# A change to a kernel

A Trainium2 kernel in Tile for eight cores. Each change is traced through the code before it is run; then its result is given, and at the end why.

## The inputs

From the reference program:

~~~python
kernel_name = 'mk_hybrid_d1_jaxref_r4_0f8b5d'
~~~

The reference program's inputs, by name, type and shape, before any split over the cores:

~~~text
L0_attn_a_x: bfloat16 [1, 2048, 512]
L0_attn_a_q_kernel: bfloat16 [512, 512]
L0_attn_a_k_kernel: bfloat16 [512, 128]
L0_attn_a_v_kernel: bfloat16 [512, 128]
L0_attn_a_out_kernel: bfloat16 [512, 512]
L0_attn_b_W_in: bfloat16 [512, 2096]
L0_attn_b_conv_w: bfloat16 [1056, 4]
L0_attn_b_conv_b: bfloat16 [1056]
L0_attn_b_A_log: bfloat16 [16]
L0_attn_b_D_skip: bfloat16 [16]
L0_attn_b_dt_bias: bfloat16 [16]
L0_attn_b_norm_w: bfloat16 [1024]
L0_attn_b_W_out: bfloat16 [1024, 512]
L0_ffn_gate_w: bfloat16 [1408, 512]
L0_ffn_up_w: bfloat16 [1408, 512]
L0_ffn_down_w: bfloat16 [512, 1408]
L0_ffn_gate_s: bfloat16 [1408]
L0_ffn_up_s: bfloat16 [1408]
L0_ffn_down_s: bfloat16 [512]
~~~

## The kernel

This version passes the check below. Parts that the changes do not touch are left out, as marked.

~~~python
import numpy as np
import concourse.bass as bass
from concourse import mybir
BF = mybir.dt.bfloat16
F32 = mybir.dt.float32
I32 = mybir.dt.int32
AF = mybir.ActivationFunctionType
ALU = mybir.AluOpType
AX = mybir.AxisListType
ALLCORES = ("core_a", "core_b", "hbm")
GRP = [list(range(8))]
NI = 11
def input_shard_spec():
    return {"L0_attn_a_x": (None, ALLCORES, None)}
def _tables():
    import ml_dtypes
    p = np.arange(128)
    ident = np.eye(128)
    t1 = (p[:, None] > p[None, :]).astype(np.float32)
    t2 = (p[:, None] <= p[None, :]).astype(np.float32)
    bd = ((p[:, None] // 16) == (np.arange(512)[None, :] // 64)).astype(np.float32)
    ones = np.ones((128, 128))
# ... lines 23 to 38 left out
def kernel(tc, ins, outs):
    nc = tc.nc
    V, S, T, G = nc.vector, nc.scalar, nc.tensor, nc.gpsimd
# ... lines 42 to 49 left out
    with ExitStack() as es:
        P = es.enter_context(tc.sbuf_pool(name="pp", bufs=1))
        W = es.enter_context(tc.sbuf_pool(name="ww", bufs=2))
        def pt(shape, dt, name):
            return P.tile(shape, dt, name=name)
        def wt(shape, dt, name, bufs=None):
            return W.tile(shape, dt, name=name, tag=name, **({} if bufs is None else {"bufs": bufs}))
        P0P = tc.sbuf_pool(name="p0s", bufs=1)
        P0 = P0P.__enter__()
        def w0(shape, dt, name):
            return P0.tile(shape, dt, name=name, tag=name, bufs=2)
        def p0t(shape, dt, name):
            return P0.tile(shape, dt, name=name)
# ... lines 63 to 69 left out
        ident = cst[:, 0:128]
        T1 = cst[:, 128:256]
        T2 = cst[:, 256:384]
        ones = cst[:, 384:512]
        bdm = cst[:, 512:1024]
        wqkv = p0t([128, 4, 768], BF, "wqkv")
# ... lines 76 to 101 left out
        nw = pt([128, 8], BF, "nw")
        with nc.allow_non_contiguous_dma(reason="small parameter loads"):
            for a in range(2):
                o = pid * 128 + 384 * a
# ... lines 106 to 112 left out
            nc.sync.dma_start(out=cw[:], in_=ins["L0_attn_b_conv_w"][0:1024, :].rearrange("(k p) w -> p k w", p=128))
            nc.sync.dma_start(out=cwB[:], in_=ins["L0_attn_b_conv_w"][1024:1040, :].unsqueeze(0).to_broadcast([8, 16, 4]))
            nc.sync.dma_start(out=cwC[:], in_=ins["L0_attn_b_conv_w"][1040:1056, :].unsqueeze(0).to_broadcast([8, 16, 4]))
            nc.sync.dma_start(out=cbr[:], in_=ins["L0_attn_b_conv_b"].rearrange("(o c) -> o c", o=1))
            nc.sync.dma_start(out=dtb[:], in_=ins["L0_attn_b_dt_bias"].rearrange("(o c) -> o c", o=1))
            nc.sync.dma_start(
                out=alog[:], in_=ins["L0_attn_b_A_log"].rearrange("(o c) -> o c", o=1).to_broadcast([128, 16])
            )
            for e in range(2):
                nc.sync.dma_start(
                    out=dsk[64 * e : 64 * e + 64, :],
                    in_=ins["L0_attn_b_D_skip"].rearrange("(k e) -> e k", e=2)[e : e + 1, :].to_broadcast([64, 8]),
                )
            nc.sync.dma_start(out=nw[:], in_=ins["L0_attn_b_norm_w"].rearrange("(k p) -> p k", p=128))
        eps = pt([128, 2], F32, "eps")
        V.memset(eps[:, 0:1], 1e-5)
        V.memset(eps[:, 1:2], 1e-6)
        def rsq_act(var, n, scale, eps_col, name):
            l = wt([128, n], F32, name + "_l")
            S.activation(l[:], var, AF.Ln, bias=eps[:, eps_col : eps_col + 1], scale=scale)
            r = wt([128, n], F32, name + "_r")
            S.activation(r[:], l[:], AF.Exp, scale=-0.5)
            return r
        def rsq_newton(var, eps_v, name):
            v = wt([128, 1], F32, name + "_v")
            V.tensor_scalar(v[:], var, eps_v, None, op0=ALU.add)
            yi = wt([128, 1], I32, name + "_i")
            V.tensor_scalar(yi[:], v[:].bitcast(I32), 1, None, op0=ALU.logical_shift_right)
            y = wt([128, 1], F32, name + "_y0")
            V.tensor_scalar(y[:].bitcast(I32), yi[:], -1, 1597463007, op0=ALU.mult, op1=ALU.add)
            hv = wt([128, 1], F32, name + "_hv")
            V.tensor_scalar(hv[:], v[:], -0.5, None, op0=ALU.mult)
            for it in range(3):
                a = wt([128, 1], F32, f"{name}_a{it}")
                V.scalar_tensor_tensor(a[:], y[:], hv[:], y[:], op0=ALU.mult, op1=ALU.mult)
                y2 = wt([128, 1], F32, f"{name}_y{it + 1}")
                V.scalar_tensor_tensor(y2[:], a[:], 1.5, y[:], op0=ALU.add, op1=ALU.mult)
                y = y2
            return y
        def layernorm_gen(src, dst, bank, fast=False, wait=0):
            st = wt([128, 6], F32, "bst")
# ... lines 154 to 162 left out
            for _ in range(wait):
                yield
            tp = bank(BF)
            for k in range(4):
                T.transpose(tp[:, 128 * k : 128 * k + 128], xn[:, 128 * k : 128 * k + 128], ident)
            V.tensor_copy(dst, tp[:, 0:512].rearrange("p (k t) -> p k t", k=4))
        def layernorm_T(src, dst, bank, fast=False):
            for _ in layernorm_gen(src, dst, bank, fast):
                pass
        def rsq(var, scale, eps_col, name):
            return rsq_act(var, 1, scale, eps_col, name)
        KVW = 256 + 2 * 136
        send = p0t([128, KVW], BF, "send")
        vsend = send[:, 256:KVW].rearrange("p (c g d) -> p c g d", c=2, g=4)
        V.memset(send[:, 256:KVW], 1.0)
        kv = pt([128, 8, KVW], BF, "kv")
        qT = pt([128, 2, 2, 4, 128], BF, "qT")
        PSA = tc.psum_pool(name="pa", bufs=1)
        pa = PSA.__enter__()
        def sptile():
            return pa.tile([128, 2, 512], F32, name="sp", tag="sp", bufs=3)
        def mbank(dt=F32):
            if dt == F32:
                return pa.tile([128, 512], F32, name="mb", tag="mb")
            return pa.tile([128, 1024], BF, name="mb16", tag="mb")
        with tc.manual_schedule(engines={mybir.EngineType.PE, mybir.EngineType.Activation}):
# ... lines 189 to 191 left out
            V.memset(wz[:], 0.0)
            wm = mbank()
            for _ in range(10):
                T.matmul(wm[:], lhsT=wz[:, 0:128], rhs=wz[:], start=True, stop=True)
            pk = spa[:, 0, :].rearrange("p (h c) -> p h c", h=2)
            pkt = spa[:, 1, :]
            pq = [spc[:, h, :] for h in range(2)]
            tps = [spb[:, h, :].bitcast(BF) for h in range(2)]
            lns = [layernorm_gen(xt[:, h, :], xnT1[:, h], lambda dt, h=h: tps[h], fast=True, wait=1) for h in range(2)]
            for h in range(2):
                next(lns[h])
# ... lines 203 to 216 left out
            kb = P0.tile([128, 2, 4, 2, 16], BF, name="kb")
            V.tensor_copy(kb[:].rearrange("p h g b c -> p h (g b c)"), pk[:, :, 0:128])
            kr = P0.tile([128, 2, 64], BF, name="kr")
            V.tensor_tensor(kr[:], rope[:], rk[:].unsqueeze(2).to_broadcast([128, 2, 64]), op=ALU.mult)
            ka = P0.tile([128, 2, 4, 32], BF, name="ka")
            kbb = P0.tile([128, 2, 4, 2, 16], BF, name="kbb")
            V.tensor_tensor(ka[:], kb[:].rearrange("p h g b c -> p h g (b c)"), kr[:, :, 0:32].unsqueeze(2).to_broadcast([128, 2, 4, 32]), op=ALU.mult)
            for e in range(2):
                V.tensor_tensor(kbb[:, :, :, e, :], kb[:, :, :, 1 - e, :], kr[:, :, 32 + 16 * e : 48 + 16 * e].unsqueeze(2).to_broadcast([128, 2, 4, 16]), op=ALU.mult)
            kf = P0.tile([128, 2, 128], BF, name="kf")
            V.tensor_tensor(kf[:].rearrange("p h c -> p (h c)"), ka[:].rearrange("p h g d -> p (h g d)"), kbb[:].rearrange("p h g b c -> p (h g b c)"), op=ALU.add)
            for h in range(2):
                S.activation(vsend[:, h, :, 0:32], pk[:, h, 128:256].rearrange("p (g d) -> p g d", g=4), AF.Copy)
            for h in range(2):
                for u in range(2):
                    T.matmul(
                        pkt[64 * h : 64 * h + 64, 128 * u : 128 * u + 128],
                        lhsT=kf[:, h, 64 * u : 64 * u + 64],
                        rhs=ident,
                        start=True,
                        stop=True,
                        tile_position=(0, 64 * h),
                        skip_group_check=True,
                    )
            V.tensor_copy(send[:, 0:256], pkt[:, 0:256])
            with tc.collective(replica_groups=GRP, shared_outs=[kv[:]], sems=1) as cc:
                (rs,) = cc.sems
                inc = cc.remote_dma_broadcast_einops(kv[:], send[:], remote_sem=rs, repeat="R p c -> S p R c")
                cc.wait_inc(rs, inc, acquire=[kv[:]])
            with nc.allow_non_contiguous_dma(reason="weight loads"):
                for w_, src in (
                    (wo, ins["L0_attn_a_out_kernel"].rearrange("(k p) n -> p k n", p=128)),
                    (win, ins["L0_attn_b_W_in"].rearrange("(k p) n -> p k n", p=128)),
                    (wout, ins["L0_attn_b_W_out"].rearrange("(k p) n -> p k n", p=128)),
                ):
                    G.tensor_copy(w_[0:1, 0, 0:1], kv[0:1, 0, 0:1])
                    nc.sync.dma_start(out=w_[:], in_=src)
            def q_start(h):
                sq = w0([128, 512], BF, "sqq")
                S.activation(sq[:], pq[h], AF.Square, accum_out=ssq[:, h : h + 1])
                rq = rsq_act(ssq[:, h : h + 1], 1, 1.0 / 512, 1, "rmsq")
                b = w0([128, 16, 2, 16], BF, "bq")
                S.activation(b[:].rearrange("p a b c -> p (a b c)"), pq[h], AF.Copy)
                return b, rq
            def q_finish(h, b, rq):
                rr = w0([128, 64], BF, "rrq")
                V.tensor_scalar(rr[:], rope[:, h, :], rq[:], None, op0=ALU.mult)
                a = w0([128, 16, 32], BF, "aq")
                bb = w0([128, 16, 2, 16], BF, "bbq")
                V.tensor_tensor(a[:], b[:].rearrange("p a b c -> p a (b c)"), rr[:, 0:32].unsqueeze(1).to_broadcast([128, 16, 32]), op=ALU.mult)
                for e in range(2):
                    V.tensor_tensor(bb[:, :, e, :], b[:, :, 1 - e, :], rr[:, 32 + 16 * e : 48 + 16 * e].unsqueeze(1).to_broadcast([128, 16, 16]), op=ALU.mult)
                f = pt([128, 2, 4, 2, 32], BF, f"fq{h}")
                for u in range(2):
                    V.tensor_tensor(
                        f[:, u].rearrange("p j e d -> p e j d"),
                        a[:].rearrange("p (u e j) d -> p u e j d", u=2, e=2)[:, u],
                        bb[:].rearrange("p (u e j) b c -> p u e j (b c)", u=2, e=2)[:, u],
                        op=ALU.add,
                    )
                yield
                for u in range(2):
                    pt_ = mbank()
                    for j in range(4):
                        for c in range(2):
                            T.matmul(
                                pt_[64 * c : 64 * c + 64, 128 * j : 128 * j + 128],
                                lhsT=f[:, u, j].rearrange("p e d -> p (e d)"),
                                rhs=ident,
                                start=True,
                                stop=True,
                                tile_position=(0, 64 * c),
                                skip_group_check=True,
                            )
                    V.tensor_copy(qT[:, h, u].rearrange("p j t -> p (j t)"), pt_[:])
                    yield
            q0 = q_start(0)
            for k in range(4):
                T.matmul(pq[1], lhsT=xnT1[:, 1, k, :], rhs=wqkv[:, k, 0:512], start=(k == 0), stop=(k == 3))
            for _ in q_finish(0, *q0):
                pass
            q1 = q_finish(1, *q_start(1))
            next(q1)
            S.preload_act_table_set("exp_and_others")
        f32s = pt([128, 64], F32, "f32s")
        def f32copy(off, src, n):
            V.tensor_copy(f32s[:, off : off + n], src)
            return f32s[:, off : off + n]
        P0P.__exit__(None, None, None)
        LATE = es.enter_context(tc.sbuf_pool(name="late", bufs=1, reuse_waits="tile"))
        def lt_(shape, dt, name):
            return LATE.tile(shape, dt, name=name)
        diag = lt_([128, 8, 4, 128], BF, "diag")
        wsend = diag[:].rearrange("p k w t -> p (k w t)")[:, 0:3072].rearrange("p (a n c) -> p a n c", a=2, n=3)
        WA = [pt([128, 8, 3, 512], BF, f"WA{a}") for a in range(2)]
        def weights():
            gsf = f32copy(0, gs[:], 2)
            usf = f32copy(2, us[:], 2)
            dsf = f32copy(4, dsc[:], 4)
            for a in range(2):
                V.tensor_scalar(gw[:, a, :], gw[:, a, :], gsf[:, a : a + 1], None, op0=ALU.mult)
                V.tensor_scalar(uw[:, a, :], uw[:, a, :], usf[:, a : a + 1], None, op0=ALU.mult)
                for k in range(4):
                    V.tensor_scalar(dw[:, a, k, :], dw[:, a, k, :], dsf[:, k : k + 1], None, op0=ALU.mult)
                yield
                tp = mbank(BF)
                for k in range(4):
                    T.transpose(tp[:, 128 * k : 128 * k + 128], gw[:, a, 128 * k : 128 * k + 128], ident)
                    T.transpose(tp[:, 512 + 128 * k : 640 + 128 * k], uw[:, a, 128 * k : 128 * k + 128], ident)
                V.tensor_copy(wsend[:, a, 0:2, :].rearrange("p n c -> p (n c)"), tp[:])
                yield
                tp = mbank(BF)
                for k in range(4):
                    T.transpose(tp[:, 128 * k : 128 * k + 128], dw[:, a, k, :], ident)
                V.tensor_copy(wsend[:, a, 2, :], tp[:, 0:512])
                yield
                with tc.collective(replica_groups=GRP, shared_outs=[WA[a][:]], sems=1) as cc:
                    (rs,) = cc.sems
                    ov = WA[a][:].rearrange("p r n c -> p r (n c)")
                    inc = cc.remote_dma_broadcast_einops(ov, wsend[:, a].rearrange("p n c -> p (n c)"), remote_sem=rs, repeat="R p c -> S p R c")
                    cc.wait_inc(rs, inc, acquire=[WA[a][:]])
        def unit(n):
            return (0, n) if n < 8 else (1, n - 3)
        def gT(k, n):
            a, r = unit(n)
            return WA[a][:, r, 0, 128 * k : 128 * k + 128]
        def uT(k, n):
            a, r = unit(n)
            return WA[a][:, r, 1, 128 * k : 128 * k + 128]
        def dT(n):
            a, r = unit(n)
            return WA[a][:, r, 2, :]
        encT = pt([128, 2, 4, 128], BF, "encT")
        SC = float(1.0 / np.sqrt(np.float32(32.0)))
        pending = []
        cur = [mbank]
        def anybank(dt=F32):
            return cur[0](dt)
        def attention():
            def scores(h, u, r):
                sp = [sptile() for _ in range(2)]
                for c in range(2):
                    for e in range(2):
                        o = 64 * c + 32 * e
                        T.matmul(
                            sp[c][:, e, :],
                            lhsT=kv[o : o + 32, r, 128 * u : 128 * u + 128],
                            rhs=qT[o : o + 32, h, u].rearrange("p j t -> p (j t)"),
                            start=True,
                            stop=True,
                            tile_position=(o, 0),
                        )
                return sp
            steps = [(h, u, r) for h in range(2) for u in range(2) for r in range(8)]
            nxt = scores(*steps[0])
            for i, (h, u, r) in enumerate(steps):
                sp = nxt
                if r == 0:
                    acc = pa.tile([128, 8, 34], F32, name="acc", tag="acc")
                prs = []
                for c in range(2):
                    pr = wt([128, 2, 512], BF, "pr", bufs=4)
                    S.activation(pr[:], sp[c][:], AF.Exp, scale=SC)
                    prs.append(pr)
                if i + 1 < len(steps):
                    nxt = scores(*steps[i + 1])
                def pv(c, prs=prs, acc=acc, u=u, r=r):
                    for e in range(2):
                        for j in range(4):
                            o = 256 + 136 * c + 34 * (2 * u + e)
                            T.matmul(
                                acc[:, 4 * e + j, 0:33],
                                lhsT=prs[c][:, e, 128 * j : 128 * j + 128],
                                rhs=kv[:, r, o : o + 33],
                                start=(r == 0 and c == 0 and e == 0 and j == 0),
                                stop=(r == 7 and c == 1 and e == 1 and j == 3),
                                skip_group_check=True,
                            )
                pv(0)
                yield
                pv(1)
                if r == 7:
                    rcp = wt([128, 8], F32, "rcp")
                    V.reciprocal(rcp[:], acc[:, :, 32])
                    enc = wt([128, 8, 32], BF, "enc")
                    V.tensor_tensor(enc[:], acc[:, :, 0:32], rcp[:].unsqueeze(2).to_broadcast([128, 8, 32]), op=ALU.mult)
                    def finish(enc=enc, u=u, h=h):
                        tp = anybank(BF)
                        ev = enc[:].rearrange("p a b -> p (a b)")
                        for e in range(2):
                            T.transpose(tp[:, 128 * e : 128 * e + 128], ev[:, 128 * e : 128 * e + 128], ident)
                        V.tensor_copy(encT[:, h, 2 * u : 2 * u + 2, :], tp[:, 0:256].rearrange("p (e t) -> p e t", e=2))
                    pending.append(finish)
        A = pt([128, 16], F32, "A")
        winBC = pt([128, 4, 2, 8, 16], BF, "winBC")
        cbz = pt([128, 1280], BF, "cbz")
        dtz = pt([128, 16], BF, "dtz")
        diagB = lt_([128, 4, 128], BF, "diagB")
        diagC = lt_([128, 4, 128], BF, "diagC")
        diagD = lt_([128, 8, 128], BF, "diagD")
        zs = lt_([128, 8, 256], BF, "zs")
        xpre = lt_([128, 10, 259], BF, "xpre")
        cwf = pt([128, 40], F32, "cwf")
        bwz = lt_([128, 2, 2, 8, 128], BF, "bwz")
        def weights_b():
            G.memset(cbz[:], 0.0)
            G.memset(dtz[:], 0.0)
            G.tensor_copy(cbz[0:1, 0:1024], cbr[:, 0:1024])
            G.tensor_copy(dtz[0:1, :], dtb[:])
            for m in range(2):
                o = 2048 + 16 * m
                G.tensor_copy(winBC[:, :, m], win[:, :, o : o + 16].unsqueeze(2).to_broadcast([128, 4, 8, 16]))
                o = 1024 + 16 * m
                G.tensor_copy(
                    cbz[0:1, 1024 + 128 * m : 1152 + 128 * m].rearrange("p (a b) -> p a b", a=8),
                    cbr[:, o : o + 16].unsqueeze(1).to_broadcast([1, 8, 16]),
                )
            for c in range(2):
                G.memset(bwz[:, c], 0.0)
            yield
            G.tensor_copy(cwf[:, 0:32], cw[:].rearrange("p k w -> p (k w)"))
            G.tensor_copy(cwf[:, 32:36], cwB[:])
            G.tensor_copy(cwf[:, 36:40], cwC[:])
            for k in range(8):
                for w in range(4):
                    G.tensor_scalar(diag[:, k, w, :], ident, cwf[:, 4 * k + w : 4 * k + w + 1], None, op0=ALU.mult)
                yield
            for w in range(4):
                G.tensor_scalar(diagB[:, w, :], ident, cwf[:, 32 + w : 33 + w], None, op0=ALU.mult)
                G.tensor_scalar(diagC[:, w, :], ident, cwf[:, 36 + w : 37 + w], None, op0=ALU.mult)
            G.tensor_copy(f32s[:, 26:34], dsk[:])
            G.tensor_copy(f32s[:, 34:42], nw[:])
            dskf, nwf = f32s[:, 26:34], f32s[:, 34:42]
            yield
            for k in range(8):
                G.tensor_scalar(diagD[:, k, :], ident, dskf[:, k : k + 1], None, op0=ALU.mult)
                G.tensor_scalar(wout[:, k, :], wout[:, k, :], nwf[:, k : k + 1], None, op0=ALU.mult)
                yield
            al = wt([128, 16], F32, "al")
            G.tensor_scalar(al[:], alog[:], 87.0, None, op0=ALU.min)
            ae = wt([128, 16], F32, "ae")
            S.activation(ae[:], al[:], AF.Exp)
            G.tensor_scalar(A[:], ae[:], -1.0, None, op0=ALU.mult)
            yield
        x3 = x1
        xn3T = pt([128, 4, 259], BF, "xn3T")
        def ffn(xin, h, xout, bank, tanh=False, fast=False, ship=None):
            xT = wt([128, 4, 128], BF, "fxT")
            yield from layernorm_gen(xin, xT[:], bank, fast=fast, wait=3 if tanh else 0)
            yield
            if not tanh and ship is None:
                S.preload_act_table_set("silu_and_others")
            hid = wt([128, NI, 128], BF, "hid")
            sg = wt([128, NI, 128], BF, "sg", bufs=1)
            step = 3 if tanh else 4
            for n0 in range(0, NI, step):
# ... lines 473 to 480 left out
                if tanh:
                    gb = wt([128, 384], BF, "gb")
                    V.tensor_copy(gb[:, 0:w], pg[:, 0:w])
                    yield
                    th = wt([128, 384], BF, "th")
                    S.activation(th[:, 0:w], gb[:, 0:w], AF.Tanh, scale=0.5)
                    hg_ = wt([128, 384], BF, "hgt")
                    V.tensor_scalar(hg_[:, 0:w], th[:, 0:w], 0.5, 0.5, op0=ALU.mult, op1=ALU.add)
                    V.tensor_tensor(sgv, hg_[:, 0:w], gb[:, 0:w], op=ALU.mult)
                else:
# ... lines 491 to 496 left out
                V.tensor_tensor(hid[:, n0:n1, :].rearrange("p n t -> p (n t)"), sgv, pu[:, 0:w], op=ALU.mult)
                yield
            if not tanh and ship is None:
                S.preload_act_table_set("natural_log_exp_and_others")
            if tanh:
                yield "down"
            if ship is not None:
                for a in (0, 256):
                    po = bank()
                    for n in range(NI):
                        T.matmul(po[:, 0:256], lhsT=hid[:, n, :], rhs=dT(n)[:, a : a + 256], start=(n == 0), stop=(n == NI - 1))
                    V.tensor_tensor(xout[:, a : a + 256], xin[:, a : a + 256], po[:, 0:256], op=ALU.add)
                    ship(a, a + 256)
                return
            po = bank()
            for n in range(NI):
                T.matmul(po[:], lhsT=hid[:, n, :], rhs=dT(n), start=(n == 0), stop=(n == NI - 1))
                if tanh and n % 3 == 2:
                    yield True
            if tanh:
                yield "add"
            V.tensor_tensor(xout, xin, po[:], op=ALU.add)
            yield
        def chain1(h, bank, tanh=False):
            po = bank()
            for j in range(4):
                T.matmul(po[:], lhsT=encT[:, h, j, :], rhs=wo[:, j, :], start=(j == 0), stop=(j == 3))
                if tanh and j == 1:
                    yield True
            V.tensor_tensor(x1[:, h, :], xt[:, h, :], po[:], op=ALU.add)
            yield
            yield from ffn(x1[:, h, :], h, x2[:, h, :], bank, tanh=tanh, fast=not tanh)
            yield from layernorm_gen(x2[:, h, :], xn3T[:, :, 3 + 128 * h : 131 + 128 * h], bank, fast=not tanh, wait=3 if tanh else 0)
            yield
        def run(gen):
            for _ in gen:
                pass
        actorder = es.enter_context(tc.manual_schedule(engines={mybir.EngineType.Activation}))
        with tc.manual_schedule(engines={mybir.EngineType.PE}):
            holding = state = False
            def first_side():
                yield from q1
                yield from weights()
            side = first_side()
            for i, _ in enumerate(attention()):
                if not holding:
                    while pending:
                        pending.pop(0)()
                if i == 13:
                    run(side)
                    run(weights_b())
                if i == 17:
                    side = chain1(0, anybank, tanh=True)
                if i != 16 and not (state == "down" and i > 27):
                    state = next(side, False)
                    if state == "down" and i <= 27:
                        state = next(side, False)
                    holding = state is True
        PSA.__exit__(None, None, None)
        PSB = tc.psum_pool(name="pb", bufs=8)
        pb = PSB.__enter__()
        def bank(dt=F32):
            if dt == F32:
                return pb.tile([128, 512], F32, name="xb", tag="xb")
            return pb.tile([128, 1024], BF, name="xb16", tag="xb")
        cur[0] = bank
        def warm(n):
            wmt = bank()
            for _ in range(n):
                T.matmul(wmt[:], lhsT=ident, rhs=cst[:, 0:512], start=True, stop=True)
        def ln_xn(src, newton=False):
            st = wt([128, 6], F32, "bst")
            V.bn_stats(st[:], src)
            mv = wt([128, 2], F32, "bmv")
            V.bn_aggr(mv[:], st[:])
            r = rsq_newton(mv[:, 1:2], 1e-5, "lnn") if newton else rsq_act(mv[:, 1:2], 1, 1.0, 0, "lnr")
            xn = wt([128, 512], BF, "xn")
            V.tensor_scalar(xn[:], src, mv[:, 0:1], r[:], op0=ALU.subtract, op1=ALU.mult)
            return xn
        def ln_T(xn, dst):
            tp = bank(BF)
            for k in range(4):
                T.transpose(tp[:, 128 * k : 128 * k + 128], xn[:, 128 * k : 128 * k + 128], ident)
            V.tensor_copy(dst, tp[:, 0:512].rearrange("p (k t) -> p k t", k=4))
        def gates(xT, hid, n0):
            n1 = min(NI, n0 + 4)
            w = (n1 - n0) * 128
            pg, pu = bank(), bank()
            for wT, pp in ((gT, pg), (uT, pu)):
                for n in range(n0, n1):
                    o = 128 * (n - n0)
                    for k in range(4):
                        T.matmul(pp[:, o : o + 128], lhsT=wT(k, n), rhs=xT[:, k, :], start=(k == 0), stop=(k == 3))
            sg = wt([128, 512], BF, "sgt")
            S.activation(sg[:, 0:w], pg[:, 0:w], AF.Silu)
            V.tensor_tensor(hid[:, n0:n1, :].rearrange("p n t -> p (n t)"), sg[:, 0:w], pu[:, 0:w], op=ALU.mult)
        with tc.manual_schedule(engines={mybir.EngineType.PE}):
            while pending:
                pending.pop(0)()
            S.preload_act_table_set("natural_log_exp_and_others")
            hs = pt([128, 4, 3], BF, "hs")
            hg = pt([128, 9, 12], BF, "hg")
            V.memset(hg[:, 0, :], 0.0)
            xs = lt_([128, 10, 256], BF, "xs")
            xdt = lt_([128, 2, 1024], BF, "xdt")
            xT_ = lt_([128, 2, 1024], BF, "xT_")
            dtA = pt([128, 2, 16], BF, "dtA")
            dtR = pt([128, 2, 16, 16], BF, "dtR")
            ecum = pt([128, 2, 2, 128], BF, "ecum")
            cp = pt([128, 2, 2, 128], BF, "cp")
            tot = pt([128, 2, 2], F32, "tot")
            etot = pt([128, 2, 2], F32, "etot")
            S0 = pt([128, 2, 2, 64], F32, "S0")
            Mt = kv[:].rearrange("p r c -> p (r c)")[:, 0:4096].rearrange("p (c h t) -> p c h t", c=2, h=16)
            gath = win[:].rearrange("p k n -> p (k n)")[:, 0:8192].rearrange("p (r n c) -> p r n c", r=8, n=2)
            osend = encT[:].rearrange("p h k t -> p h (k t)")
            Hb = qT[:].rearrange("p h u j t -> p h u (j t)")
            def inx(h, q, eng):
                c0 = 3 + 128 * h
                px = bank()
                nm = 4 if q < 2 else 2
                for m in range(nm):
                    for k in range(4):
                        if q < 2:
                            o = 1024 + 128 * (4 * q + m)
                            lt = win[:, k, o : o + 128]
                        else:
                            lt = winBC[:, k, m].rearrange("p a b -> p (a b)")
                        T.matmul(px[:, 128 * m : 128 * m + 128], lhsT=lt, rhs=xn3T[:, k, c0 : c0 + 128], start=(k == 0), stop=(k == 3))
                dst = xpre[:, 4 * q : 4 * q + nm, c0 : c0 + 128]
                src = px[:, 0 : 128 * nm].rearrange("p (m t) -> p m t", m=nm)
                if eng is V:
                    V.tensor_copy(dst, src)
                else:
                    return lambda: S.activation(dst, src, AF.Copy)
            def inz(h, q):
                c0 = 3 + 128 * h
                pz = bank()
                for m in range(4):
                    n = 4 * q + m
                    for k in range(4):
                        T.matmul(pz[:, 128 * m : 128 * m + 128], lhsT=win[:, k, 128 * n : 128 * n + 128], rhs=xn3T[:, k, c0 : c0 + 128], start=(k == 0), stop=(k == 3))
                return lambda: S.activation(zs[:, 4 * q : 4 * q + 4, 128 * h : 128 * h + 128], pz[:].rearrange("p (m t) -> p m t", m=4), AF.Silu)
            def conv(h, q):
                t0 = 128 * h
                pc = bank()
                nm = 4 if q < 2 else 2
                for i in range(nm):
                    m = 4 * q + i
                    o = 128 * i
                    for w in range(4):
                        dg = diag[:, m, w, :] if m < 8 else (diagB if m == 8 else diagC)[:, w, :]
                        T.matmul(pc[:, o : o + 128], lhsT=dg, rhs=xpre[:, m, t0 + w : t0 + w + 128], start=(w == 0), stop=False)
                    T.matmul(pc[:, o : o + 128], lhsT=cbz[:, 128 * m : 128 * m + 128], rhs=ones, start=False, stop=True)
                return lambda: S.activation(xs[:, 4 * q : 4 * q + nm, t0 : t0 + 128], pc[:, 0 : 128 * nm].rearrange("p (m t) -> p m t", m=nm), AF.Silu)
            po = bank()
            for j in range(4):
                T.matmul(po[:], lhsT=encT[:, 1, j, :], rhs=wo[:, j, :], start=(j == 0), stop=(j == 3))
            V.tensor_tensor(x1[:, 1, :], xt[:, 1, :], po[:], op=ALU.add)
            xn2 = ln_xn(x1[:, 1, :])
            S.preload_act_table_set("silu_and_others")
            while True:
                state = next(side, None)
                if state == "add":
                    break
            fx = wt([128, 4, 128], BF, "fxT")
# ... lines 663 to 665 left out
            gates(fx, hid, 0)
            xn3a = ln_xn(x2[:, 0, :], newton=True)
            gates(fx, hid, 4)
            ln_T(xn3a, xn3T[:, :, 3:131])
# ... lines 670 to 672 left out
            for n in range(NI):
                T.matmul(po[:], lhsT=hid[:, n, :], rhs=dT(n), start=(n == 0), stop=(n == NI - 1))
            V.tensor_tensor(x2[:, 1, :], x1[:, 1, :], po[:], op=ALU.add)
            xn3b = ln_xn(x2[:, 1, :])
            evs = [inx(0, q, S) for q in (2, 0, 1)]
# ... lines 678 to 680 left out
            V.tensor_copy(hs[:], xn3T[:, :, 256:259])
            with tc.collective(replica_groups=GRP, shared_outs=[hg[:, 1:9, :]], sems=1) as cc:
                (rs,) = cc.sems
                inc = cc.remote_dma_broadcast_einops(hg[:, 1:9, :], hs[:].rearrange("p k t -> p (k t)"), remote_sem=rs, repeat="R p c -> S p R c")
                cc.wait_inc(rs, inc, acquire=[hg[:, 1:9, :]])
            pd = bank()
            for c in range(2):
                for k in range(4):
                    T.matmul(pd[:, 16 * c : 16 * c + 16], lhsT=xn3T[:, k, 3 + 128 * c : 131 + 128 * c], rhs=win[:, k, 2080:2096], start=(k == 0), stop=False)
                T.matmul(pd[:, 16 * c : 16 * c + 16], lhsT=ones, rhs=dtz[:], start=False, stop=True)
            ab = wt([128, 32], F32, "ab")
            mx = wt([128, 32], F32, "mx")
            V.tensor_scalar(mx[:], pd[:, 0:32], 0.0, None, op0=ALU.max)
            V.scalar_tensor_tensor(ab[:], pd[:, 0:32], 0.0, mx[:], op0=ALU.min, op1=ALU.subtract)
            e1 = wt([128, 32], F32, "e1")
            S.activation(e1[:], ab[:], AF.Exp)
            l1 = wt([128, 32], F32, "l1")
            S.activation(l1[:], e1[:], AF.Ln, bias=1.0)
            dt = pt([128, 2, 16], F32, "dt")
            V.tensor_tensor(dt[:].rearrange("p c h -> p (c h)"), mx[:], l1[:], op=ALU.add)
            da = wt([128, 2, 16], F32, "da")
            V.tensor_tensor(da[:], dt[:], A[:].unsqueeze(1).to_broadcast([128, 2, 16]), op=ALU.mult)
            V.tensor_scalar(dtA[:], da[:], -104.0, None, op0=ALU.max)
            V.tensor_copy(dtR[:], dtA[:].unsqueeze(3).to_broadcast([128, 2, 16, 16]))
            t1a = WA[1][:, 0:3].rearrange("p r n c -> p (r n c)")[:, 0:4096].rearrange("p (i m t) -> p i m t", i=8, m=4)
            def decay_in(c, q, eng):
                eng.tensor_tensor(t1a[:, 4 * c + q], T1.unsqueeze(1).to_broadcast([128, 4, 128]), dtA[:, c, 4 * q : 4 * q + 4].unsqueeze(2).to_broadcast([128, 4, 128]), op=ALU.mult)
            def decay(c, q):
                pl = bank()
                for m in range(4):
                    T.matmul(pl[:, 128 * m : 128 * m + 128], lhsT=t1a[:, 4 * c + q, m, :], rhs=T2, start=True, stop=True)
                S.activation(Mt[:, c, 4 * q : 4 * q + 4, :].rearrange("p m t -> p (m t)"), pl[:], AF.Exp)
            dq = [(1, q) for q in range(4)] + [(0, q) for q in range(4)]
            for i_ in (0, 2, 4, 6):
# ... lines 715 to 719 left out
            pf = bank()
            T.matmul(pf[:, 0:32], lhsT=T1, rhs=dtA[:].rearrange("p c h -> p (c h)"), start=True, stop=True)
            ef = wt([128, 32], F32, "ef")
            S.activation(ef[:], pf[:, 0:32], AF.Exp)
            wv = pt([128, 2, 16], F32, "wv")
            V.tensor_tensor(wv[:].rearrange("p c h -> p (c h)"), ef[:], dt[:].rearrange("p c h -> p (c h)"), op=ALU.mult)
            pcu = bank()
            for c in range(2):
                for g in range(2):
                    o = 256 * c + 128 * g
                    T.matmul(pcu[:, o : o + 128], lhsT=dtR[:, c, 8 * g : 8 * g + 8, :].rearrange("p a b -> p (a b)"), rhs=T2, start=True, stop=True)
            S.activation(ecum[:].rearrange("p c g t -> p (c g t)"), pcu[:], AF.Exp)
            V.tensor_copy(tot[:], pcu[:].rearrange("p (c g t) -> p c g t", c=2, g=2)[:, :, :, 127])
            S.activation(etot[:], tot[:], AF.Exp)
            decay(*dq[0])
            decay(*dq[1])
# ... lines 736 to 738 left out
            decay(*dq[4])
            convs.append(conv(1, 1))
            for i_ in (5, 6, 7):
                decay(*dq[i_])
# ... lines 743 to 757 left out
            def state_T(c):
                tsl = slice(128 * c, 128 * c + 128)
                tb = bank(BF)
                T.transpose(tb[:, 0:128], xs[:, 8, tsl], ident)
                bt = wt([128, 16], BF, "bt")
                V.tensor_copy(bt[:], tb[:, 0:16])
                for g in range(2):
                    dst = bwz[:, c, g].rearrange("p h m -> p (h m)")
                    dst = bass.AP(dst.tensor, dst.offset, [list(dst.ap[0]), [144, 8], [1, 16]])
                    V.tensor_tensor(dst, bt[:].unsqueeze(1).to_broadcast([128, 8, 16]), wv[:, c, 8 * g : 8 * g + 8].unsqueeze(2).to_broadcast([128, 8, 16]), op=ALU.mult)
                tp = bank(BF)
                for k in range(8):
                    T.transpose(tp[:, 128 * k : 128 * k + 128], xs[:, k, tsl], ident)
                V.tensor_copy(xT_[:, c, :], tp[:])
            def state_mm(c):
                pst = bank()
                for g in range(2):
                    for hh in range(8):
                        T.matmul(pst[:, 64 * g : 64 * g + 64], lhsT=bwz[:, c, g, hh, :], rhs=xT_[:, c, 512 * g + 64 * hh : 512 * g + 64 * hh + 64], start=(hh == 0), stop=(hh == 7))
                V.tensor_copy(S0[:, c], pst[:, 0:128].rearrange("p (g q) -> p g q", g=2))
                hq = "p (h q) -> p h q"
                G.tensor_tensor(xdt[:, c, :].rearrange(hq, h=16), xT_[:, c, :].rearrange(hq, h=16), dt[:, c].unsqueeze(2).to_broadcast([128, 16, 64]), op=ALU.mult)
            def mask(c):
                tsl = slice(128 * c, 128 * c + 128)
                pg = bank()
                T.matmul(pg[:, 0:128], lhsT=xs[0:16, 8, tsl], rhs=xs[0:16, 9, tsl], start=True, stop=True)
                gm = wt([128, 128], BF, "gm")
                V.tensor_tensor(gm[:], pg[:, 0:128], T2, op=ALU.mult)
                V.tensor_tensor(cp[:, c], ecum[:, c], xs[:, 9, tsl].unsqueeze(1).to_broadcast([128, 2, 128]), op=ALU.mult)
                return gm
# ... lines 788 to 822 left out
            H = pt([128, 2, 2, 64], BF, "H")
# ... lines 824 to 854 left out
            def inter(c, b, py):
                for m in range(4):
                    T.matmul(py[:, 128 * m : 128 * m + 128], lhsT=Hb[:, c, b, 128 * m : 128 * m + 128], rhs=cp[:, c, b, :], start=False, stop=(m == 3), skip_group_check=True)
# ... lines 858 to 917 left out
~~~

## The check

Each version is built for the chip and then run in the instruction-level simulator with its race detector on. The run must end, and the outputs must be finite and agree with the reference within bounds. A version can fail by a data race, a semaphore race, a deadlock, NaN or inf, wrong values, a read of memory that it has not written, or a refusal by the build. The simulator fills memory that was never written with NaN and refuses most reads of bytes that still belong to an earlier tile. Tile gives a tile its slot at its first write; tiles of one tag take their slots in the order in which the code first writes them, while other ready work may be reordered; a deadlock over slots is found when the kernel is built.

## Change 1, to the kernel above

~~~diff
--- before.py
+++ after.py
@@ -251,6 +251,7 @@
                 ):
                     G.tensor_copy(w_[0:1, 0, 0:1], kv[0:1, 0, 0:1])
                     nc.sync.dma_start(out=w_[:], in_=src)
+            fqs = []
             def q_start(h):
                 sq = w0([128, 512], BF, "sqq")
                 S.activation(sq[:], pq[h], AF.Square, accum_out=ssq[:, h : h + 1])
@@ -267,6 +268,7 @@
                 for e in range(2):
                     V.tensor_tensor(bb[:, :, e, :], b[:, :, 1 - e, :], rr[:, 32 + 16 * e : 48 + 16 * e].unsqueeze(1).to_broadcast([128, 16, 16]), op=ALU.mult)
                 f = pt([128, 2, 4, 2, 32], BF, f"fq{h}")
+                fqs.append(f)
                 for u in range(2):
                     V.tensor_tensor(
                         f[:, u].rearrange("p j e d -> p e j d"),
@@ -352,6 +354,67 @@
         cur = [mbank]
         def anybank(dt=F32):
             return cur[0](dt)
+        LIM = 400.0
+        xs = lt_([128, 10, 256], BF, "xs")
+        enc_true = xs[:].rearrange("p m t -> p (m t)")[:, 0:1024].rearrange("p (h n d) -> p h n d", h=2, n=16)
+        flag = pt([128, 1], I32, "flag")
+        def guard_check():
+            G.memset(enc_true, 0.0)
+            nsq = wt([128, 2, 16], F32, "nsq", bufs=1)
+            for h in range(2):
+                sqf = WA[1][:, h, 0, :]
+                fv = fqs[h][:].rearrange("p u j e d -> p (u j e d)")
+                V.tensor_tensor(sqf, fv, fv, op=ALU.mult)
+                V.tensor_reduce(nsq[:, h], sqf.rearrange("p (n d) -> p n d", d=32), axis=AX.X, op=ALU.add)
+                yield
+            nm = wt([128, 1], F32, "nsqm", bufs=1)
+            V.tensor_reduce(nm[:], nsq[:].rearrange("p h n -> p (h n)"), axis=AX.X, op=ALU.max)
+            ind = wt([128, 1], BF, "nind", bufs=1)
+            V.tensor_scalar(ind[:], nm[:], LIM, None, op0=ALU.is_gt)
+            yield
+            pc = mbank()
+            T.matmul(pc[:, 0:1], lhsT=ones, rhs=ind[:], start=True, stop=True)
+            V.tensor_scalar(flag[:], pc[:, 0:1], 0.5, None, op0=ALU.is_gt)
+            yield
+        def true_max_rows():
+            pf_ = WA[1][:, 0:2].rearrange("p r n c -> p (r n c)")
+            prob = pf_[:, 0:2048]
+            probT = WA[1][:, 2:4].rearrange("p r n c -> p (r n c)")[:, 0:2048].rearrange("p (s t) -> p s t", s=16)
+            for h in range(2):
+                for hd in range(16):
+                    u, e, j = hd // 8, (hd // 4) % 2, hd % 4
+                    def logits(k):
+                        o, r0 = 64 * (k // 2) + 32 * e, 4 * (k % 2)
+                        ps = mbank()
+                        T.matmul(
+                            ps[:].rearrange("p (r s) -> p r s", r=4),
+                            lhsT=qT[o : o + 32, h, u, j, :],
+                            rhs=kv[o : o + 32, r0 : r0 + 4, 128 * u : 128 * u + 128],
+                            start=True,
+                            stop=True,
+                            tile_position=(o, 0),
+                        )
+                        return ps
+                    m4 = wt([128, 4], F32, "tm4", bufs=1)
+                    for k in range(4):
+                        V.tensor_reduce(m4[:, k : k + 1], logits(k)[:], axis=AX.X, op=ALU.max)
+                    nm = wt([128, 1], F32, "tnm", bufs=1)
+                    V.tensor_reduce(nm[:], m4[:], axis=AX.X, op=ALU.max)
+                    V.tensor_scalar(nm[:], nm[:], -SC, None, op0=ALU.mult)
+                    for k in range(4):
+                        S.activation(prob[:, 512 * k : 512 * k + 512], logits(k)[:], AF.Exp, scale=SC, bias=nm[:])
+                    for k in range(2):
+                        tp = mbank(BF)
+                        for i in range(8):
+                            T.transpose(tp[:, 128 * i : 128 * i + 128], prob[:, 1024 * k + 128 * i : 1024 * k + 128 * i + 128], ident)
+                        V.tensor_copy(probT[:, 8 * k : 8 * k + 8, :].rearrange("p s t -> p (s t)"), tp[:])
+                    pv = mbank()
+                    for k in range(16):
+                        o = 256 + 136 * (k // 8) + 34 * (2 * u + e)
+                        T.matmul(pv[:, 0:33], lhsT=probT[:, k, :], rhs=kv[:, k % 8, o : o + 33], start=(k == 0), stop=(k == 15))
+                    rc = wt([128, 1], F32, "trc", bufs=1)
+                    V.reciprocal(rc[:], pv[:, 32:33])
+                    V.tensor_scalar(enc_true[:, h, hd, :], pv[:, 0:32], rc[:], None, op0=ALU.mult)
         def attention():
             def scores(h, u, r):
                 sp = [sptile() for _ in range(2)]
@@ -400,6 +463,11 @@
                     V.reciprocal(rcp[:], acc[:, :, 32])
                     enc = wt([128, 8, 32], BF, "enc")
                     V.tensor_tensor(enc[:], acc[:, :, 0:32], rcp[:].unsqueeze(2).to_broadcast([128, 8, 32]), op=ALU.mult)
+                    V.copy_predicated(
+                        enc[:].rearrange("p a b -> p (a b)"),
+                        flag[:].to_broadcast([128, 256]),
+                        enc_true[:, h, 8 * u : 8 * u + 8, :].rearrange("p a b -> p (a b)"),
+                    )
                     def finish(enc=enc, u=u, h=h):
                         tp = anybank(BF)
                         ev = enc[:].rearrange("p a b -> p (a b)")
@@ -536,13 +604,18 @@
             holding = state = False
             def first_side():
                 yield from q1
+                yield from guard_check()
                 yield from weights()
             side = first_side()
             for i, _ in enumerate(attention()):
                 if not holding:
                     while pending:
                         pending.pop(0)()
-                if i == 13:
+                if i == 7:
+                    flagged = nc.values_load(flag[0:1, 0:1], min_val=0, max_val=1)
+                    with tc.If(flagged > 0):
+                        true_max_rows()
+                if i == 14:
                     run(side)
                     run(weights_b())
                 if i == 17:
@@ -597,7 +670,6 @@
             hs = pt([128, 4, 3], BF, "hs")
             hg = pt([128, 9, 12], BF, "hg")
             V.memset(hg[:, 0, :], 0.0)
-            xs = lt_([128, 10, 256], BF, "xs")
             xdt = lt_([128, 2, 1024], BF, "xdt")
             xT_ = lt_([128, 2, 1024], BF, "xT_")
             dtA = pt([128, 2, 16], BF, "dtA")
~~~

### Trace

1. Hunks in order.
 - `fqs = []` and `fqs.append(f)`: keep handles to the two `fq{h}` tiles of pool `pp`.
 - `xs` moves up in pool `late` (5120 bytes a partition, unchanged). `enc_true` is a view of its first 1024 elements. `flag` is a new I32 [128, 1] in `pp`.
 - `guard_check`: G memset of `enc_true`, squares into `WA[1][:, h, 0, :]`, small `ww` tiles `nsq`, `nsqm`, `nind`, one `mb` bank, then `flag`.
 - `true_max_rows`: scratch in `WA[1][:, 0:4]`, `mb` banks, `ww` tiles `tm4`, `tnm`, `trc`, writes to `enc_true`.
 - `attention`: `V.copy_predicated` on `enc`.
 - Driver: `yield from guard_check()`, `tc.If` at i = 7, `run(side)` moved from i = 13 to 14.
 - The old `xs` line is removed.

2. Does each step of `side` land where the new code needs it? `next(q1)` was called once before the loop, so it stands at the first `yield`.
 - i = 0 and i = 1: the two `qT[:, 1, u]` blocks.
 - i = 2: `q1` ends; memset and h = 0 squares.
 - i = 3: h = 1 squares.
 - i = 4: `nm`, `ind`.
 - i = 5: the matmul and `flag`.
 - i = 6: scaling for a = 0. i = 7: gate and up transposes. i = 8: down transposes.
 - i = 9: collective 0 and scaling for a = 1. i = 10, i = 11: transposes. i = 12: collective 1, generator ends.
 `flag` is written in the code at i = 5 and loaded at i = 7, before that trip's `next(side, False)`. `run(side)` at 14 finds nothing left, and `weights_b` still runs once, before `chain1` starts at 17.

3. When is `flag` first consumed by `copy_predicated`? `attention` yields after `pv(0)`; `pv(1)` and the `r == 7` block run on the next resumption. For step 7 that is after trip i = 7's body, hence after the `If`. Later units end at steps 15, 23 and 31, and the last block runs as the generator finishes. So every predicated copy follows both the memset and the optional overwrite of `enc_true` in program order, and Tile records those dependencies.

4. Is everything read by `guard_check` written? `fqs[0]` is filled by `q_finish(0)`, run to its end. `fqs[1]` is filled before the first `yield` of `q1`. Both u halves are written by the add loop, so all 512 columns exist. `sqf` is written whole before its reduction. `nsq[:, h]` is written for both h before the max. `ones` is a slice of `cst`, which later code also reads. No unwritten read is left here.

5. Shapes and dtypes in the guard. `fv` is 2·4·2·32 = 512, the same as `WA[1][:, h, 0, :]`. The reduction views it as 16 groups of 32 and sums into F32 `nsq`, so no low-precision accumulator appears. `ind` is bf16 [128, 1] and holds 0 or 1. `lhsT=ones, rhs=ind` gives the count on every partition in fp32 PSUM, exact up to 128. `V.tensor_scalar(flag[:], pc[:, 0:1], 0.5, None, op0=ALU.is_gt)` has one PSUM input and an SBUF output, which the Trainium skill allows for the Vector engine. The result is 0 or 1, inside `min_val=0, max_val=1`.

6. Would the guard fire? `rq` comes from a mean square with `scale=1.0 / 512`, so a row's 512 normalised entries have squares that sum to about 512, or 32 a head on average, apart from any factor in `rope`. More than 400 in one head would need most of the row's energy there. The branch is probably not taken. Step 7 covers the taken case.

7. Taken branch, indices. For k = 0..3, `o = 64*(k//2)+32*e` and `r0 = 4*(k%2)`: column block s = 4k + r' equals 8c + r. `probT[:, k]` then pairs with `kv[:, k % 8, 256 + 136*(k//8) + 34*(2*u+e)]`, the same c and r. Head `hd = 8u+4e+j` matches the `acc` index `4*e+j` inside `8*u:8*u+8`. Scratch: `pf_` has 2·3·512 = 3072 elements and 2048 are used; `probT` likewise, in r = 2:4. The row maximum is scaled by `-SC` and used as bias, so it gives an ordinary softmax. Both h are read; `qT[:, 1]` was filled at i = 0 and 1. Sound either way.

8. Can `mb` (one slot) lock up around the `If`? The tile before the block is `pc`, whose last reader is the `flag` write. Inside, each `logits(k)` tile is consumed by the next V or S instruction before the next `mbank()`; then two `tp`, then `pv`, each read before the next is asked for. After the block comes the `tp` of `weights` at i = 7. No `mb` tile spans the block.
 `sp` has three slots. The `Exp`s of step 7 are issued before `scores(8)`, so its second tile can take a freed slot. The live `nxt`, `acc` and `pr` tiles cross the block without being asked for inside it.

9. Does the scratch in `WA[1]` race with peers' broadcasts? A peer may reach its second collective earlier. Collective 1 declares `shared_outs=[WA[a][:]]`, and Tile makes peers wait for ready signals. That signal follows this core's earlier accesses to the tile, in trips 2 to 7, while the collective is traced at i = 12. `gT` with a = 1 is read only later in `ffn`. The ordering closes.

10. Does moving `xs` up touch bytes of `p0s` tiles still in use? `late` opens after `P0P.__exit__` with `reuse_waits="tile"`, so the memset waits on the old occupants. Of the SBUF tiles of `q1`, only `f` (in `pp`), `ident` and `qT` are used after its first yield; rotary temporaries `a`, `bb`, `rr` are read before it. The `late` total is unchanged. Later `conv` overwrites `xs` by Silu after the last predicated read, a tracked dependency, and fills all ten m blocks before `state_T` and `mask` use blocks 0 to 9.

11. Is `copy_predicated` legal? Output, mask and data all start at partition 0 in SBUF, so the start-partition check named for `CopyPredicated` in the Trainium skill is met. The mask is an int32 broadcast of `flag`, the data bf16, all [128, 256]. With mask 0, `enc` stays as the normal path left it. Whether the builder wants mask and data of equal width, the Trainium skill does not say.

12. Space: new tiles are `nsq` (128 bytes) and six of 16 bytes or less. Growth is a few hundred bytes at most, even with padding; the total cannot be formed from the printed lines.

13. Control flow under `manual_schedule`: `values_load` follows the V write of `flag`, and the block is scheduled as one unit. PE and Activation keep the written order, and nothing before the block in that order depends on something after it. No cycle emerges.

14. Weighing: no certain fault was found. The riskiest new access is the scratch use of `WA[1]`, closed by `shared_outs=[WA[a][:]]` on the collective traced five trips later. What remains open is acceptance of the `If` under manual scheduling and of the int32 mask with bf16 data. The forecast is a pass, with a build refusal or a deadlock as the likeliest alternatives.

Verdict before the run: it passes the check (chance of passing: 69 in 100).

### Result

The version passed the check.

## Why change 1 passed

A near version read memory that it had not written, or went out of bounds:

~~~text
concourse.bass_interp.WorkerFailure: Worker process crashed during simulation: 1 (exit code 1), 2 (exit code 1), 3 (exit code 1), 4 (exit code 1), 5 (exit code 1), 6 (exit code 1), 7 (exit code 1), 8 (exit code 1)
Worker 1 raised RuntimeError: Attempt to read data for sbuf tensor flag_342 (id: 76) accessed memory that's uninitialized
(The other workers' errors are in this exception's `raised`, and on stderr.)
~~~

From that version to this one:

~~~diff
--- before.py
+++ after.py
@@ -612,5 +612,5 @@
                     while pending:
                         pending.pop(0)()
-                if i == 5:
+                if i == 7:
                     flagged = nc.values_load(flag[0:1, 0:1], min_val=0, max_val=1)
                     with tc.If(flagged > 0):
~~~

The easiest place to break was the load of `flag` inside the driver loop. `flag` has one writer, `V.tensor_scalar(flag[:], pc[:, 0:1], 0.5, None, op0=ALU.is_gt)`, and it is issued only when `side` reaches the fourth stretch of `guard_check`.

`next(q1)` has run once before the loop. Trips 0 and 1 therefore take the two `qT` blocks, trip 2 ends `q1` and squares `fqs[0]`, trip 3 squares `fqs[1]`, trip 4 makes `ind`, and trip 5 writes `flag`.

In each trip the `if i == ...` test stands above `state = next(side, False)`. With `if i == 5:` the `values_load` is traced before that same trip's write, so no earlier write exists for Tile to order it after. The near version's message says exactly this: tensor `flag_342` "accessed memory that's uninitialized".

With `if i == 7:` the write of trip 5 precedes the load in program order, and Tile tracks the dependency. By the same count trip 6 would also follow the write (not run).

The upper limit holds too: the `r == 7` block of step 7 runs on the resumption after trip 7's body, so the first `V.copy_predicated` follows the `If`. The deciding order comes from the code; the refusal of the unwritten read comes from the message.

On a chip. No chip run of this version is shown, and a pass in the simulator leaves that open.

The trace in hindsight. The forecast was right. Step 2 decided it: "`flag` is written in the code at i = 5 and loaded at i = 7, before that trip's `next(side, False)`". The recount agrees, trip by trip up to 12. Step 3 closes the other end.

Step 14 named the `WA[1]` scratch as the riskiest access, whereas the near version broke at the `flag` load.

Step 9's "is read only later in `ffn`" is doubtful: `gates` also takes `gT`, through `((gT, pg), (uT, pu))`, though its printed calls stop at n = 7, where `a` is 0, and a call for n = 8 to 10 would stand in left-out lines. The `gT` reads of `ffn` itself are left out, so that clause rested on unseen lines. Step 10's ten `conv` blocks lean partly on left-out calls.

The pass settles that the build accepts the `If` and the int32 mask with bf16 data. It does not show that the taken branch was executed.

To carry over. When a value made by a generator is loaded at a fixed trip of the loop that drives it, count the yields up to its write, and check whether the load stands above or below `next` in that trip.
